# A change to a kernel

A Trainium2 kernel in Tile. Each change is traced through the code before it is run; then its result is given, and at the end why.

## The inputs

The reference program's inputs, by name, type and shape:

~~~text
x: float32 [16, 256, 32, 32]
L0_conv_w_proj: float32 [256, 768]
L0_conv_b_proj: float32 [768]
L0_conv_w_out: float32 [256, 256]
L0_conv_b_out: float32 [256]
L1_conv_gn1_w: float32 [256]
L1_conv_gn1_b: float32 [256]
L1_conv_gn2_w: float32 [256]
L1_conv_gn2_b: float32 [256]
L1_conv_qkv_w: float32 [768, 256]
L1_conv_proj_w: float32 [256, 256]
L1_conv_proj_b: float32 [256]
L1_conv_phys_bias: float32 [1, 8, 1, 1]
L1_conv_mlp_w1: float32 [1024, 256]
L1_conv_mlp_b1: float32 [1024]
L1_conv_mlp_w2: float32 [256, 1024]
L1_conv_mlp_b2: float32 [256]
~~~

## The kernel

This version passes the check below. Parts that the changes do not touch are left out, as marked.

~~~python
from contextlib import ExitStack
import concourse.bass as bass
import concourse.tile as tile
from concourse import mybir
from concourse.masks import make_identity
from concourse._compat import with_exitstack
F32 = mybir.dt.float32
I32 = mybir.dt.int32
AF = mybir.ActivationFunctionType
ALU = mybir.AluOpType
AX = mybir.AxisListType
P = 128
GROUPS = 32
EPS = 1e-5
HEADS0, D0 = 4, 64
HEADS1, D1 = 8, 32
TB = 512
HALF = P // 2
DEN_MAX = 1e25
DEN_MIN = 1e-20
class Later:
    def __init__(self):
        self.queue = []
    def after(self, steps, fn):
        self.queue.append([steps, fn])
    def tick(self):
        due = []
        for q in self.queue:
            q[0] -= 1
        due = [q for q in self.queue if q[0] <= 0]
        self.queue = [q for q in self.queue if q[0] > 0]
        for _, fn in due:
            fn()
    def flush(self):
        while self.queue:
            self.tick()
# ... lines 37 to 58 left out
):
    nc = tc.nc
    B, C, S = x.shape
    HID = mlp_w1T.shape[1]
    CC = C // P
    SB = S // P
    NT = S // TB
    HC = HID // P
    GSZ = C // GROUPS
    const = ctx.enter_context(tc.tile_pool(name="const", bufs=1))
    wp = const.tile([P, CC, 3, HEADS0, D0], F32, name="wp")
    for t in (1, 0, 2):
        for cc in range(CC):
            (nc.gpsimd if cc else nc.scalar).dma_start(
                wp[:, cc, t],
                w_proj[cc * P : (cc + 1) * P, :].rearrange(
                    "p (h t d) -> p t h d", t=3, d=D0
                )[:, t],
            )
    bp = b_proj.rearrange("(g i t d) -> i t d g", i=2, t=3, d=D0)
    bqk = const.tile([P, 3, HEADS0 // 2], F32, name="bqk")
    for i in range(2):
        for t in range(3):
            nc.gpsimd.dma_start(bqk[i * D0 : (i + 1) * D0, t, :], bp[i, t])
    pb = const.tile([P, HEADS1], F32, name="pb")
    nc.gpsimd.dma_start(pb, phys_bias.partition_broadcast(P))
    def load_vec(v, n, name):
        t = const.tile([P, n], F32, name=name)
        nc.gpsimd.dma_start(t, v.rearrange("(c p) -> p c", p=P))
        return t
    bo = load_vec(b_out, CC, "bo")
    g1w = load_vec(gn1_w, CC, "g1w")
    g1b = load_vec(gn1_b, CC, "g1b")
    g2w = load_vec(gn2_w, CC, "g2w")
    g2b = load_vec(gn2_b, CC, "g2b")
    pjb = load_vec(proj_b, CC, "pjb")
    m1b = load_vec(mlp_b1, HC, "m1b")
    m2b = load_vec(mlp_b2, CC, "m2b")
    def load_mat(w, name):
        k, n = w.shape
        t = const.tile([P, k // P, n], F32, name=name)
        nc.scalar.dma_start(t, w.rearrange("(c p) n -> p c n", p=P))
        return t
    wo = load_mat(w_out, "wo")
    wq = load_mat(qkv_wT, "wq")
    wpj = load_mat(proj_wT, "wpj")
    w1 = load_mat(mlp_w1T, "w1")
    w2 = load_mat(mlp_w2T, "w2")
    ident = const.tile([P, P], F32, name="ident")
    make_identity(nc, ident)
    gind = const.tile([P, P // GSZ], F32, name="gind")
    nc.vector.tensor_reduce(
        gind, ident.rearrange("p (g j) -> p g j", j=GSZ), AX.X, ALU.add
    )
    gavg = const.tile([P, P // GSZ, GSZ], F32, name="gavg")
    nc.vector.tensor_scalar(
        gavg,
        gind.unsqueeze(2).to_broadcast([P, P // GSZ, GSZ]),
        1.0 / GSZ,
        None,
        ALU.mult,
    )
    gavg = gavg.rearrange("p g j -> p (g j)")
    mhalf = const.tile([P, CC], F32, name="mhalf")
    nc.gpsimd.memset(mhalf, -0.5)
    ones = const.tile([P, D0], F32, name="ones")
    nc.gpsimd.memset(ones, 1.0)
    ebias = const.tile([P, HEADS1], F32, name="ebias")
    nc.scalar.activation(ebias, pb, AF.Exp)
    eones = const.tile([P, HEADS1, D1], F32, name="eones")
    nc.vector.tensor_copy(eones, ebias.unsqueeze(2).to_broadcast([P, HEADS1, D1]))
    bvo = const.tile([P, CC], F32, name="bvo")
    in_range = const.tile([P, 1], I32, name="in_range")
    with ExitStack() as first:
        first_pass(
            first, tc, x, out,
            dict(
                wp=wp, bqk=bqk, pb=pb, bo=bo, g1w=g1w, g1b=g1b, g2w=g2w,
                g2b=g2b, pjb=pjb, m1b=m1b, m2b=m2b, wo=wo, wq=wq, wpj=wpj, w1=w1,
                w2=w2, ident=ident, gavg=gavg, mhalf=mhalf, ones=ones, eones=eones,
                bvo=bvo,
                in_range=in_range,
            ),
        )
    good = nc.values_load(in_range[0:1, 0:1], min_val=0, max_val=1)
    with tc.If(good == 0):
        with ExitStack() as again:
            general_pass(
                again, tc, x, out,
                dict(
                    wp=wp, bqk=bqk, pb=pb, bo=bo, g1w=g1w, g1b=g1b, g2w=g2w,
                    g2b=g2b, pjb=pjb, m1b=m1b, m2b=m2b, wo=wo, wq=wq, wpj=wpj, w1=w1,
                    w2=w2, ident=ident, gavg=gavg, mhalf=mhalf, b_proj=b_proj,
                ),
            )
def first_pass(ctx, tc, x, out, k):
    nc = tc.nc
    B, C, S = x.shape
    CC, SB, NT = C // P, S // P, S // TB
    HC = k["w1"].shape[2] // P
    later = Later()
    act = ctx.enter_context(tc.tile_pool(name="act", bufs=1))
    work = ctx.enter_context(tc.tile_pool(name="work", bufs=2))
    small = ctx.enter_context(tc.tile_pool(name="small", bufs=2))
    ps_s = ctx.enter_context(
        tc.tile_pool(name="ps_s", bufs=1, space=bass.MemoryType.PSUM)
    )
    ps_a = ctx.enter_context(
        tc.tile_pool(name="ps_a", bufs=1, space=bass.MemoryType.PSUM)
    )
    dram = ctx.enter_context(
        tc.tile_pool(name="dram", bufs=4, space=bass.MemoryType.DRAM)
    )
    order, kept = [0, 1, 2], set()
    def use(n):
        order.remove(n)
        order.append(n)
    def wide(name, n=None):
        if n is None:
            n = next(m for m in order if m not in kept)
        use(n)
        return ps_s.tile([P, 2, TB], F32, tag=f"s{n}", name=name)
    def bank(name, n):
        return ps_a.tile([P, TB], F32, tag=f"b{n}", name=name)
    dsum, isum = (act.tile([P, 4 * TB // P], F32, name=n) for n in ("dsum", "isum"))
    for tot in (dsum, isum):
        nc.gpsimd.memset(tot, 0.0)
    def load_x(b):
        t = act.tile([P, CC, S], F32, tag="x", name=f"x_{b}", bufs=3)
        for cc in range(CC):
            nc.sync.dma_start(t[:, cc, :], x[b, cc * P : (cc + 1) * P, :])
        return t
    cols = [P]
    def product(o, w, r, **flags):
        for c0 in range(0, P, cols[0]):
            sl = slice(c0, c0 + cols[0])
            nc.tensor.matmul(o[sl], w[:, sl], r, **flags)
    def denominators(key, d, n, waits, then):
        w = 4 * TB // P
        spread = work.tile([P, w], F32, tag="spread", name=f"sp_{key}", bufs=2)
        row = dram.tile([4 * TB // n, n], F32, tag="row", name=f"row_{key}", bufs=4)
        full = work.tile([P, CC * TB], F32, tag="full", name=f"rd_{key}", bufs=1)[:, :n]
        nc.sync.dma_start(spread, d[::32].rearrange("p (a b) -> p a b", b=w))
        def invert():
            inverse = work.tile([P, w], F32, tag="inverse", name=f"inv_{key}", bufs=2)
            tc.keep_in_program_order(nc.vector.reciprocal(inverse, spread))
            nc.sync.dma_start(row.rearrange("r (a b) -> (r a) b", b=w), inverse)
            nc.gpsimd.tensor_add(dsum, dsum, spread)
            nc.gpsimd.tensor_add(isum, isum, inverse)
            num = P * n // (4 * TB)
            for r in range(P // num):
                nc.sync.dma_start(
                    full[r * num : (r + 1) * num], row[r].partition_broadcast(num)
                )
            later.after(waits[1], lambda: then(full))
        later.after(waits[0], invert)
    def den_copy(key, den):
        d = work.tile([P, TB], F32, tag="d", name=f"d_{key}", bufs=1)
        nc.scalar.copy(d, den)
        return d
    def attention_a(b, qT, kT, v, project):
        key, D, lag = f"a_{b}", D0, 2
        items = [(t, c) for t in range(NT) for c in range(CC)]
        units = [(i, kb) for i in range(len(items)) for kb in range(SB)]
        res = act.tile([P, CC, S], F32, tag="res", name=f"res_{key}")
        accs, held, sums = {}, {}, {}
        def scores(i, kb):
# ... lines 226 to 238 left out
            e = work.tile([P, 2, TB], F32, tag="e", name=f"e_{key}_{i}_{kb}", bufs=8)
            nc.scalar.activation(e, s, AF.Exp, scale=float(D) ** -0.5)
            return i, kb, e
        def weigh(i, kb, e):
            t, c = items[i]
            if kb == 0:
                if i % 2:
                    acc = wide(f"acc_{key}_{i}", 2)
                    accs[i] = [acc[:, h, :] for h in range(2)]
                else:
                    accs[i] = [bank(f"acc_{key}_{i}_{h}", h) for h in range(2)]
            for h in range(2):
                for g in range(2):
                    nc.tensor.matmul(
                        accs[i][h][g * D : (g + 1) * D, :],
                        v[h * HALF : (h + 1) * HALF, kb, c * 2 + g],
                        e[h * HALF : (h + 1) * HALF, g, :],
                        start=(kb == 0),
                        stop=(kb == SB - 1),
                    )
            if kb == 0:
                held[i] = e
                return
            if kb == 1:
                sums[i] = work.tile([P, 2, TB], F32, tag="es", name=f"es_{key}_{i}", bufs=4)
            nc.vector.tensor_add(sums[i], held[i] if kb == 1 else sums[i], e)
            if kb == SB - 1:
                r = res[:, c, t * TB : (t + 1) * TB]
                one, two = accs.pop(i)
                nc.scalar.copy(r, one)
                nc.vector.tensor_add(r, r, two)
                if i % 2:
                    kept.discard(2)
                if c == CC - 1:
                    later.after(1, lambda: normalise(t))
        def normalise(t):
            half = TB // 2
            den = wide(f"den_{key}_{t}")[:, 0, :]
            for c in range(CC):
                for g in range(2):
                    for h in range(2):
                        j = (2 * g + h) * 32
                        nc.tensor.matmul(
                            den[j : j + 32, c * half : (c + 1) * half],
                            k["ones"][:, :32],
                            sums[t * CC + c][:, g, h * half : (h + 1) * half],
                            start=True,
                            stop=True,
                        )
            denominators(
                f"{key}_{t}", den_copy(f"{key}_{t}", den), CC * TB,
                (2, 5) if t < NT - 1 else (1, 1),
                lambda full: scale(t, full),
            )
        def scale(t, full):
            r = res[:, :, t * TB : (t + 1) * TB]
            halves = [
                y.rearrange(form, c=CC, h=2)
                for y, form in ((r, "p c (h q) -> p c h q"), (full, "p (h c q) -> p c h q"))
            ]
            tc.keep_in_program_order(nc.vector.tensor_mul(halves[0], *halves))
            later.after(1 if t < NT - 1 else 4, lambda: project(t, res))
        cols[0] = 32
        pending = []
        for n, u in enumerate(units):
            pending.append(scores(*u))
            if n == len(units) - 1:
                break
            if n >= lag:
                weigh(*pending.pop(0))
            yield
        while pending:
            weigh(*pending.pop(0))
            if not pending:
                cols[0] = P
            yield
    def attention_b(b, qT, kT, v, project):
        key, D = f"b_{b}", D1
        G = P // D
        items = [(NT - 1, 0)]
        items += [(t, 0) for t in range(NT - 1)] + [(t, 1) for t in range(NT)]
        units = [(i, kb) for i in range(len(items)) for kb in range(0, SB, 2)]
        res, sums = {}, {}
        def scores(i, kb):
            t, c = items[i]
            es = []
            for m in range(2):
                if m == 0:
                    one, two = (bank(f"s_{key}_{i}_{kb}_{n}", n) for n in range(2))
                    tiles = [None, wide(f"s_{key}_{i}_{kb}_1")]
                    outs = [one, two, tiles[1][:, 0, :], tiles[1][:, 1, :]]
                else:
                    tiles = [wide(f"s_{key}_{i}_{kb + 1}_{n}") for n in range(2)]
                    outs = [tiles[g // 2][:, g % 2, :] for g in range(G)]
                for g in range(G):
                    for h in range(0, P, HALF):
# ... lines 335 to 342 left out
                for n in range(G // 2):
                    e = work.tile(
# ... lines 345 to 353 left out
        def add(i, kb, es, block):
            if kb == 0 and block == 0:
                sums[i] = [
                    work.tile([P, 2, TB], F32, tag="es", name=f"es_{key}_{i}_{n}", bufs=4)
                    for n in range(G // 2)
                ]
                return
            for n in range(G // 2):
                d = sums[i][n]
                ins = nc.vector.tensor_add(d, es[n] if kb == 0 else d, es[2 * block + n])
                if block:
                    tc.keep_in_program_order(ins)
        def weigh(i, kb, es):
            t, c = items[i]
            acc = bank(f"acc_{key}_{i}_{kb}", 0)
            for m in range(2):
                for g in range(G):
                    nc.tensor.matmul(
                        acc[g * D : (g + 1) * D, :],
                        v[:, kb + m, c * G + g],
                        es[2 * m + g // 2][:, g % 2, :],
                        start=(m == 0),
                        stop=(m == 1),
                    )
            if t not in res:
                res[t] = act.tile(
                    [P, CC, TB], F32, tag="res1" if t == NT - 1 else "res",
                    name=f"res_{key}_{t}",
                )
            r = res[t][:, c, :]
            if kb == 0:
                nc.scalar.copy(r, acc)
            else:
                nc.vector.tensor_add(r, r, acc)
            if kb == SB - 2:
                later.after(1, lambda: normalise(i, r, i == len(items) - 1))
        def normalise(i, r, last):
            t, c = items[i]
            den = bank(f"den_{key}_{i}", 1)
            for g in range(G):
                nc.tensor.matmul(
                    den[g * D : (g + 1) * D, :],
                    k["eones"][:, c * G + g],
                    sums[i][g // 2][:, g % 2, :],
                    start=True,
                    stop=True,
                )
            denominators(
                f"{key}_{i}", den_copy(f"{key}_{i}", den), TB,
                ((3, 5) if b + 1 < B else (1, 1)) if last else (1, 1),
                lambda full: scale(i, r, last, full),
            )
        def scale(i, r, last, full):
            t, c = items[i]
            tc.keep_in_program_order(nc.vector.tensor_mul(r, r, full))
            if c == CC - 1:
                wait = (10 if b + 1 < B else 1) if last else 1
                later.after(wait, lambda: project(t, res[t]))
        cols[0] = D
        pending = None
        for u in units:
            now = scores(*u)
            add(*now, 0)
            if pending:
                weigh(*pending)
            add(*now, 1)
            pending = now
            yield
        weigh(*pending)
        yield
        cols[0] = P
    def out_proj(key, w, nk, src, bias, xs, t, stats):
        ps = wide(f"{key}_{t}")
        for co in range(CC):
            for kc in range(nk):
                product(
                    ps[:, co, :],
                    w[:, kc, co * P : (co + 1) * P],
                    src(kc),
                    start=(kc == 0),
                    stop=(kc == nk - 1),
                )
        for co in range(CC):
            y = xs[:, co, t * TB : (t + 1) * TB]
            nc.vector.scalar_tensor_tensor(
                y, ps[:, co, :], bias[:, co : co + 1], y, ALU.add, ALU.add
            )
            if stats is not None:
                nc.vector.bn_stats(stats[:, co, t, :], y)
    def group_norm(key, src, stats, gw, gb, tag, out_tile, wait):
        st = {}
        def averages(name, src):
            ps = wide(name)
            if cols[0] == P:
                product(ps[:, 0, :CC], k["gavg"], src, start=True, stop=True)
                return [(slice(0, P), ps[:, 0, :CC])]
            halves = [slice(h, h + HALF) for h in range(0, P, HALF)]
            for n, sl in enumerate(halves):
                nc.tensor.matmul(
                    ps[sl, n, :CC], k["gavg"][sl, sl], src[sl], start=True, stop=True
                )
            return [(sl, ps[sl, n, :CC]) for n, sl in enumerate(halves)]
        def means():
            mv = small.tile([P, CC, 2], F32, tag="mv", name=f"mv_{key}")
            for cc in range(CC):
                nc.vector.bn_aggr(mv[:, cc, :], stats[:, cc].rearrange("p t k -> p (t k)"))
            mean_c = small.tile([P, CC], F32, tag="mean_c", name=f"mean_c_{key}")
            nc.vector.tensor_copy(mean_c, mv[:, :, 0])
            st.update(mv=mv, mean_c=mean_c)
            later.after(wait, variances)
        def variances():
            mean = small.tile([P, CC], F32, tag="mean", name=f"mean_{key}")
            for sl, ps in averages(f"gm_{key}", st["mean_c"]):
                nc.vector.tensor_copy(mean[sl], ps)
            dv = small.tile([P, CC], F32, tag="dv", name=f"dv_{key}")
            nc.vector.tensor_sub(dv, st["mean_c"], mean)
            nc.vector.tensor_mul(dv, dv, dv)
            tv = small.tile([P, CC], F32, tag="tv", name=f"tv_{key}")
            nc.vector.tensor_add(tv, dv, st["mv"][:, :, 1])
            st.update(mean=mean, tv=tv)
            later.after(1 if cols[0] == P else 2, apply)
        def apply():
            rstd = small.tile([P, CC], F32, tag="rstd", name=f"rstd_{key}")
            for sl, ps in averages(f"gv_{key}", st["tv"]):
                nc.vector.tensor_scalar(rstd[sl], ps, EPS, None, ALU.add)
            nc.gpsimd.tensor_tensor(rstd, rstd, k["mhalf"], ALU.pow)
            a = small.tile([P, CC], F32, tag="ga", name=f"ga_{key}")
            nc.vector.tensor_mul(a, rstd, gw)
            ma = small.tile([P, CC], F32, tag="gma", name=f"gma_{key}")
            nc.vector.tensor_mul(ma, st["mean"], a)
            c = small.tile([P, CC], F32, tag="gc", name=f"gc_{key}")
            nc.vector.tensor_sub(c, gb, ma)
            y = act.tile([P, CC, S], F32, tag=tag, name=f"gn_{key}")
            out_tile.append(y)
            for t in range(NT):
                sl = slice(t * TB, (t + 1) * TB)
                for cc in range(CC):
                    nc.vector.tensor_scalar(
                        y[:, cc, sl], src[:, cc, sl],
                        a[:, cc : cc + 1], c[:, cc : cc + 1], ALU.mult, ALU.add,
                    )
        means()
    def qkv(key, D, src, weights, b_qk, v_scale, qT, kT, v_dst):
        def qk(ch, which, t):
            ps = wide(f"qk_{key}_{ch}_{which}_{t}")[:, 0]
            for cc in range(CC):
                product(
                    ps,
                    weights(cc, which)[:, ch * P : (ch + 1) * P],
                    src[:, cc, t * TB : (t + 1) * TB],
                    start=(cc == 0),
                    stop=(cc == CC - 1),
                )
            d = (kT if which else qT)[:, ch, t * TB : (t + 1) * TB]
            if b_qk is None:
                nc.scalar.copy(d, ps)
            else:
                nc.scalar.activation(
                    d, ps, AF.Identity, bias=b_qk[:, which, ch : ch + 1]
                )
        def v(n):
            ps = wide(f"v_{key}_{n}")[:, 0]
            for i in range(2):
                sb = 2 * n + i
                for cc in range(CC):
                    product(
                        ps[:, i * C : (i + 1) * C],
                        src[:, cc, sb * P : (sb + 1) * P],
                        weights(cc, 2),
                        start=(cc == 0),
                        stop=(cc == CC - 1),
                    )
            d = v_dst[:, 2 * n : 2 * n + 2]
            ps = ps.rearrange("p (b h d) -> p b h d", b=2, d=D)
            if v_scale is None:
                nc.scalar.copy(d, ps)
            else:
                nc.vector.tensor_mul(
                    d, ps, v_scale.unsqueeze(1).to_broadcast([P, 2, C // D, D])
                )
        return (
            [
                lambda ch=ch, which=which, t=t: qk(ch, which, t)
                for ch in range(CC) for which in (1, 0) for t in range(NT)
            ],
            [lambda n=n: v(n) for n in range(SB // 2)],
        )
    def qkv_0(b, xb):
        q = act.tile([P, CC, S], F32, tag="q0", name=f"q0_{b}")
        kk = act.tile([P, CC, S], F32, tag="k0", name=f"k0_{b}")
        v = act.tile([P, SB, HEADS0, D0], F32, tag="v0", name=f"v0_{b}")
        return (q, kk, v), qkv(
            f"a{b}", D0, xb,
            lambda cc, which: k["wp"][:, cc, which].rearrange("p h d -> p (h d)"),
            k["bqk"], None, q, kk, v,
        )
    def qkv_1(b, xn):
        q = act.tile([P, CC, S], F32, tag="q1", name=f"q1_{b}")
        kk = act.tile([P, CC, S], F32, tag="k1", name=f"k1_{b}")
        v = act.tile([P, SB, HEADS1, D1], F32, tag="v1", name=f"v1_{b}")
        return (q, kk, v), qkv(
            f"b{b}", D1, xn,
            lambda cc, which: k["wq"][:, cc, which * C : (which + 1) * C],
            None, k["eones"], q, kk, v,
        )
    def attention_0(b, qkv_tiles, xb, norm):
        q, kk, v = qkv_tiles
        stats = small.tile([P, CC, NT, 6], F32, tag="st0", name=f"st0_{b}", bufs=2)
        def project(t, res):
            out_proj(
                f"o{b}", k["wo"], CC,
                lambda kc: res[:, kc, t * TB : (t + 1) * TB],
                k["bvo"], xb, t, stats,
            )
            if t == NT - 1:
                norm(stats)
        return attention_a(b, q, kk, v, project)
    def attention_1(b, qkv_tiles, xb, norm):
        q, kk, v = qkv_tiles
        stats = small.tile([P, CC, NT, 6], F32, tag="st1", name=f"st1_{b}", bufs=2)
        def project(t, res):
            out_proj(
                f"j{b}", k["wpj"], CC,
                lambda kc: res[:, kc, :],
                k["pjb"], xb, t, stats,
            )
            if t == NT - 1:
                norm(stats)
        return attention_b(b, q, kk, v, project)
    def mlp(b, xb, hn):
        gs = {}
        def hidden(t, hc):
            ps = wide(f"m1_{b}_{t}_{hc}")[:, 0, :]
            for cc in range(CC):
                nc.tensor.matmul(
                    ps,
                    k["w1"][:, cc, hc * P : (hc + 1) * P],
                    hn[0][:, cc, t * TB : (t + 1) * TB],
                    start=(cc == 0),
                    stop=(cc == CC - 1),
                )
            g = work.tile([P, TB], F32, tag="g", name=f"g_{b}_{t}_{hc}", bufs=16)
            nc.scalar.activation(g, ps, AF.Gelu, bias=k["m1b"][:, hc : hc + 1])
            gs[t, hc] = g
        def reduce(t, co, half):
            n = TB // 2
            ps = wide(f"m2_{b}_{t}_{co}_{half}")[:, 0, :n]
            for hc in range(HC):
                product(
                    ps,
                    k["w2"][:, hc, co * P : (co + 1) * P],
                    gs[t, hc][:, half * n : (half + 1) * n],
                    start=(hc == 0),
                    stop=(hc == HC - 1),
                )
            y = xb[:, co, t * TB + half * n : t * TB + (half + 1) * n]
            nc.vector.scalar_tensor_tensor(
                y, ps, k["m2b"][:, co : co + 1], y, ALU.add, ALU.add
            )
            if half:
                nc.sync.dma_start(
                    out[b, co * P : (co + 1) * P, t * TB : (t + 1) * TB],
                    xb[:, co, t * TB : (t + 1) * TB],
                )
        return (
            [lambda t=t, hc=hc: hidden(t, hc) for t in range(NT) for hc in range(HC)],
            [
                lambda t=t, co=co, half=half: reduce(t, co, half)
                for t in range(NT) for co in range(CC) for half in range(2)
            ],
        )
    def run(stage, fill=None):
        for n, _ in enumerate(stage):
            pieces = fill.get(n, ()) if fill else ()
            if n > last:
                run_pieces(pieces, False)
            later.tick()
            if n <= last:
                run_pieces(pieces, False)
    def run_pieces(pieces, tick=True):
        for piece in pieces:
            piece()
            if tick:
                later.tick()
    xs = {0: load_x(0)}
    tiles0, (first_qk, first_v) = qkv_0(0, xs[0])
    run_pieces(first_qk + first_v)
    def fold_bias():
        ps = wide("bvo")[:, 0, :]
        for co in range(CC):
            for kc in range(CC):
                nc.tensor.matmul(
                    ps[:, co : co + 1],
                    k["wo"][:, kc, co * P : (co + 1) * P],
                    k["bqk"][:, 2, kc : kc + 1],
                    start=(kc == 0),
                    stop=(kc == CC - 1),
                )
        nc.vector.tensor_add(k["bvo"], ps[:, :CC], k["bo"])
    later.after(2, fold_bias)
    hidden, outputs = [], []
    last = NT * CC * SB // 2 - 1
    for b in range(B):
        if b + 1 < B:
            xs[b + 1] = load_x(b + 1)
        xn = []
        run(
            attention_0(
                b, tiles0, xs[b],
                lambda st, b=b, xn=xn: group_norm(
                    f"g{b}", xs[b], st, k["g1w"], k["g1b"], "res", xn, 3
                ),
            )
        )
        first = []
        if b + 1 < B:
            tiles0, (first_qk, first_v) = qkv_0(b + 1, xs[b + 1])
            first = first_qk + first_v
        run_pieces(first if b == 0 else hidden)
        later.flush()
        tiles1, (qk, v) = qkv_1(b, xn[0])
        n = len(qk) // CC
        run_pieces(qk[:n] + v[:1])
        own = [v[1], qk[n], v[2], qk[n + 1], v[3], *qk[n + 2 :]]
        fill = {m: own[2 * m : 2 * m + 2] for m in range((len(own) + 1) // 2)}
        now, end = outputs, []
        if b == 0:
            first = []
        if b == B - 1:
            now, end = outputs[:4], outputs[4:]
        rest = [[piece] for piece in now]
        at = len(fill)
        if first:
            fill[at - 1] = fill[at - 1] + first[:1]
            fill[last + 1] = first[-1:]
            pairs = [first[1:4], first[4:7], first[7:9], first[9:-1]]
            for m, pair in enumerate(pairs):
                rest.insert(3 * m + 2, pair)
        for m, pieces in enumerate(rest):
            fill[at + m] = pieces
        hn = []
        run(
            attention_1(
                b, tiles1, xs[b],
                lambda st, b=b, hn=hn: group_norm(
                    f"h{b}", xs[b], st, k["g2w"], k["g2b"], "q1", hn,
                    4 if b + 1 < B else 2,
                ),
            ),
            fill,
        )
        run_pieces(end)
        hidden, outputs = mlp(b, xs[b], hn)
    later.flush()
    run_pieces(hidden + outputs)
    ok = small.tile([P, 2], F32, name="ok", bufs=1)
    for j, (what, most) in enumerate(((dsum, DEN_MAX), (isum, 1.0 / DEN_MIN))):
        top = small.tile([P, 1], F32, tag="top", name=f"top_{j}")
        nc.vector.tensor_reduce(top, what, AX.X, ALU.add)
        nc.vector.tensor_scalar(ok[:, j : j + 1], top, most, None, ALU.is_le)
    both = small.tile([P, 1], F32, name="both", bufs=1)
    nc.vector.tensor_mul(both, ok[:, 0:1], ok[:, 1:2])
    row = bank("ok_row", 0)
    nc.tensor.transpose(row[0:1, :P], both, k["ident"])
    least = small.tile([P, 1], F32, name="least", bufs=1)
    nc.vector.tensor_reduce(least[0:1], row[0:1, :P], AX.X, ALU.min)
    nc.vector.tensor_copy(k["in_range"][0:1], least[0:1])
def general_pass(ctx, tc, x, out, k):
    nc = tc.nc
    B, C, S = x.shape
    CC, SB, NT, QT = C // P, S // P, S // TB, TB // P
    HC = k["w1"].shape[2] // P
    act = ctx.enter_context(tc.tile_pool(name="g_act", bufs=1))
    work = ctx.enter_context(tc.tile_pool(name="g_work", bufs=2))
    small = ctx.enter_context(tc.tile_pool(name="g_small", bufs=2))
    ps_s = ctx.enter_context(
        tc.tile_pool(name="g_ps_s", bufs=2, space=bass.MemoryType.PSUM)
    )
    ps_m = ctx.enter_context(
        tc.tile_pool(name="g_ps_m", bufs=4, space=bass.MemoryType.PSUM)
    )
    bv = small.tile([P, HEADS0, D0], F32, name="bv", bufs=1)
# ... lines 736 to 739 left out
    pbs = small.tile([P, HEADS1], F32, name="pbs", bufs=1)
    nc.vector.tensor_scalar(pbs, k["pb"], float(D1) ** 0.5, None, ALU.mult)
    def mm_tile(name):
        return ps_m.tile([P, TB], F32, tag="mm", name=name)
    def attention(key, H, D, qA, kA, vA, scale, bias, resT):
        nb = H // qA.shape[1]
        per = P // D
        for t in range(NT):
            tb = slice(t * TB, (t + 1) * TB)
            for h in range(H):
                lo, sl = (h % nb) * 64, h // nb
                nm = small.tile([P, QT], F32, tag="nm", name=f"nm_{key}_{t}_{h}")
                for j in range(QT):
                    qb = t * QT + j
                    s = ps_s.tile([P, NT, TB], F32, tag="s", name=f"m_{key}_{t}_{h}_{j}")
# ... lines 755 to 778 left out
                for kb in range(SB):
                    s = ps_s.tile([P, NT, TB], F32, tag="s", name=f"w_{key}_{t}_{h}_{kb}")
# ... lines 781 to 787 left out
                    e = work.tile([P, TB], F32, tag="e", name=f"e_{key}_{t}_{h}_{kb}")
# ... lines 789 to 799 left out
                rden = work.tile([P, TB], F32, tag="rden", name=f"rden_{key}_{t}_{h}")
# ... lines 801 to 804 left out
                )
    def out_proj(key, w, nk, src, bias, xs, t, stats):
        for co in range(CC):
            ps = mm_tile(f"{key}_{t}_{co}")
            for kc in range(nk):
                nc.tensor.matmul(
                    ps,
                    w[:, kc, co * P : (co + 1) * P],
                    src(kc),
                    start=(kc == 0),
                    stop=(kc == nk - 1),
                )
            y = xs[:, co, t * TB : (t + 1) * TB]
            nc.vector.scalar_tensor_tensor(
                y, ps, bias[:, co : co + 1], y, ALU.add, ALU.add
            )
            if stats is not None:
                nc.vector.bn_stats(stats[:, co, t, :], y)
    def group_norm(key, src, stats, gw, gb):
        def tiny(name):
            return small.tile([P, CC], F32, tag=name, name=f"{name}_{key}")
        mv = small.tile([P, CC, 2], F32, tag="mv", name=f"mv_{key}")
        for cc in range(CC):
            nc.vector.bn_aggr(mv[:, cc, :], stats[:, cc].rearrange("p t k -> p (t k)"))
        mean_c, mean, dv, sq, tv = (tiny(n) for n in ("mean_c", "mean", "dv", "sq", "tv"))
        ve, rstd, a, ma, c = (tiny(n) for n in ("ve", "rstd", "a", "ma", "c"))
        nc.vector.tensor_copy(mean_c, mv[:, :, 0])
        ps = mm_tile(f"gm_{key}")
        nc.tensor.matmul(ps[:, :CC], k["gavg"], mean_c, start=True, stop=True)
        nc.vector.tensor_copy(mean, ps[:, :CC])
        nc.vector.tensor_sub(dv, mean_c, mean)
        nc.vector.tensor_mul(sq, dv, dv)
        nc.vector.tensor_add(tv, sq, mv[:, :, 1])
        ps2 = mm_tile(f"gv_{key}")
        nc.tensor.matmul(ps2[:, :CC], k["gavg"], tv, start=True, stop=True)
        nc.vector.tensor_scalar(ve, ps2[:, :CC], EPS, None, ALU.add)
        nc.gpsimd.tensor_tensor(rstd, ve, k["mhalf"], ALU.pow)
        nc.vector.tensor_mul(a, rstd, gw)
        nc.vector.tensor_mul(ma, mean, a)
        nc.vector.tensor_sub(c, gb, ma)
        y = act.tile([P, CC, S], F32, tag="gn", name=f"gn_{key}")
        for cc in range(CC):
            nc.vector.tensor_scalar(
                y[:, cc, :], src[:, cc, :],
                a[:, cc : cc + 1], c[:, cc : cc + 1], ALU.mult, ALU.add,
            )
        return y
    def qkv(key, H, D, src, weights, b_qk, b_v):
        nb, per = (1, 2) if D == 64 else (2, 4)
        qA = act.tile([P, H // nb, S], F32, tag="qA", name=f"qA_{key}")
        kA = act.tile([P, H // nb, S], F32, tag="kA", name=f"kA_{key}")
        vA = act.tile([P, SB, H, 2, D], F32, tag="vA", name=f"vA_{key}")
        for i in range(nb):
            nc.gpsimd.memset(kA[i * 64 + D : i * 64 + D + 1], 1.0)
        nc.gpsimd.memset(vA[:, :, :, 1, :], 1.0)
        for ch in range(CC):
            for which, dst in ((0, qA), (1, kA)):
                for t in range(NT):
                    ps = mm_tile(f"qk_{key}_{ch}_{which}_{t}")
                    for cc in range(CC):
                        nc.tensor.matmul(
                            ps,
                            weights(cc, which)[:, ch * P : (ch + 1) * P],
                            src[:, cc, t * TB : (t + 1) * TB],
                            start=(cc == 0),
                            stop=(cc == CC - 1),
                        )
                    for i in range(per):
                        h = ch * per + i
                        lo = (h % nb) * 64
                        d = dst[lo : lo + D, h // nb, t * TB : (t + 1) * TB]
                        p = ps[i * D : (i + 1) * D, :]
                        if b_qk is None:
                            nc.vector.tensor_copy(d, p)
                        else:
                            bias = b_qk[i * D : (i + 1) * D, which, ch : ch + 1]
                            nc.vector.tensor_scalar(d, p, bias, None, ALU.add)
        for sb in range(SB):
            ps = mm_tile(f"v_{key}_{sb}")
            for cc in range(CC):
                nc.tensor.matmul(
                    ps[:, :C],
                    src[:, cc, sb * P : (sb + 1) * P],
                    weights(cc, 2),
                    start=(cc == 0),
                    stop=(cc == CC - 1),
                )
            psv = ps[:, :C].rearrange("p (h d) -> p h d", d=D)
            if b_v is None:
                nc.vector.tensor_copy(vA[:, sb, :, 0, :], psv)
            else:
                nc.vector.tensor_tensor(vA[:, sb, :, 0, :], psv, b_v, ALU.add)
        return qA, kA, vA
    with tc.For_i(0, B, 1) as b:
        xb = act.tile([P, CC, S], F32, tag="x", name="gx")
# ... lines 900 to 902 left out
        res = act.tile([P, CC, S], F32, tag="res", name="gres")
        st = small.tile([P, CC, NT, 6], F32, tag="st", name="gst0")
# ... lines 905 to 919 left out
        res1 = act.tile([P, CC, S], F32, tag="res", name="gres1")
        st1 = small.tile([P, CC, NT, 6], F32, tag="st", name="gst1")
# ... lines 922 to 936 left out
        for t in range(NT):
            g = act.tile([P, HC, TB], F32, tag="g", name=f"gg_{t}")
# ... lines 939 to 955 left out
def kernel(**inputs):
# ... lines 957 to 962 left out
    B, C, H, W = x.shape
# ... lines 964 to 978 left out
    for name, a in given.items():
        a = _np.ascontiguousarray(a)
        arrays[f"in_{name}_dram"] = a
        args.append(nc.dram_tensor(f"in_{name}_dram", a.shape, _mybir.dt.from_np(a.dtype), kind="ExternalInput").ap())
    args.append(nc.dram_tensor("out_0_dram", (B, C, H * W), F32, kind="ExternalOutput").ap())
# ... lines 984 to 988 left out
~~~

## The check

Each version is built for the chip and then run in the instruction-level simulator with its race detector on. The run must end, and the outputs must be finite and agree with the reference within bounds. A version can fail by a data race, a semaphore race, a deadlock, NaN or inf, wrong values, a read of memory that it has not written, or a refusal by the build. The simulator fills memory that was never written with NaN and refuses most reads of bytes that still belong to an earlier tile. Tile gives a tile its slot at its first write; tiles of one tag take their slots in the order in which the code first writes them, while other ready work may be reordered; a deadlock over slots is found when the kernel is built.

## Change 1, to the kernel above

~~~diff
--- before.py
+++ after.py
@@ -75,13 +75,14 @@
                     "p (h t d) -> p t h d", t=3, d=D0
                 )[:, t],
             )
-    bp = b_proj.rearrange("(g i t d) -> i t d g", i=2, t=3, d=D0)
     bqk = const.tile([P, 3, HEADS0 // 2], F32, name="bqk")
-    for i in range(2):
-        for t in range(3):
-            nc.gpsimd.dma_start(bqk[i * D0 : (i + 1) * D0, t, :], bp[i, t])
     pb = const.tile([P, HEADS1], F32, name="pb")
-    nc.gpsimd.dma_start(pb, phys_bias.partition_broadcast(P))
+    ident = const.tile([P, P], F32, name="ident")
+    make_identity(nc, ident)
+    mhalf = const.tile([P, CC], F32, name="mhalf")
+    nc.gpsimd.memset(mhalf, -0.5)
+    ones = const.tile([P, D0], F32, name="ones")
+    nc.gpsimd.memset(ones, 1.0)
     def load_vec(v, n, name):
         t = const.tile([P, n], F32, name=name)
         nc.gpsimd.dma_start(t, v.rearrange("(c p) -> p c", p=P))
@@ -97,15 +98,24 @@
     def load_mat(w, name):
         k, n = w.shape
         t = const.tile([P, k // P, n], F32, name=name)
-        nc.scalar.dma_start(t, w.rearrange("(c p) n -> p c n", p=P))
+        weights.append((t, w.rearrange("(c p) n -> p c n", p=P)))
         return t
+    weights = []
     wo = load_mat(w_out, "wo")
     wq = load_mat(qkv_wT, "wq")
     wpj = load_mat(proj_wT, "wpj")
     w1 = load_mat(mlp_w1T, "w1")
     w2 = load_mat(mlp_w2T, "w2")
-    ident = const.tile([P, P], F32, name="ident")
-    make_identity(nc, ident)
+    def load_rest():
+        bp = b_proj.rearrange("(g i t d) -> i t d g", i=2, t=3, d=D0)
+        for t in (1, 0):
+            for i in range(2):
+                nc.sync.dma_start(bqk[i * D0 : (i + 1) * D0, t, :], bp[i, t])
+        nc.sync.dma_start(pb, phys_bias.partition_broadcast(P))
+        for i in range(2):
+            nc.sync.dma_start(bqk[i * D0 : (i + 1) * D0, 2, :], bp[i, 2])
+        for t, w in weights:
+            nc.sync.dma_start(t, w)
     gind = const.tile([P, P // GSZ], F32, name="gind")
     nc.vector.tensor_reduce(
         gind, ident.rearrange("p (g j) -> p g j", j=GSZ), AX.X, ALU.add
@@ -119,14 +129,11 @@
         ALU.mult,
     )
     gavg = gavg.rearrange("p g j -> p (g j)")
-    mhalf = const.tile([P, CC], F32, name="mhalf")
-    nc.gpsimd.memset(mhalf, -0.5)
-    ones = const.tile([P, D0], F32, name="ones")
-    nc.gpsimd.memset(ones, 1.0)
     ebias = const.tile([P, HEADS1], F32, name="ebias")
-    nc.scalar.activation(ebias, pb, AF.Exp)
     eones = const.tile([P, HEADS1, D1], F32, name="eones")
-    nc.vector.tensor_copy(eones, ebias.unsqueeze(2).to_broadcast([P, HEADS1, D1]))
+    def exp_bias():
+        nc.scalar.activation(ebias, pb, AF.Exp)
+        nc.vector.tensor_copy(eones, ebias.unsqueeze(2).to_broadcast([P, HEADS1, D1]))
     bvo = const.tile([P, CC], F32, name="bvo")
     in_range = const.tile([P, 1], I32, name="in_range")
     with ExitStack() as first:
@@ -136,7 +143,7 @@
                 wp=wp, bqk=bqk, pb=pb, bo=bo, g1w=g1w, g1b=g1b, g2w=g2w,
                 g2b=g2b, pjb=pjb, m1b=m1b, m2b=m2b, wo=wo, wq=wq, wpj=wpj, w1=w1,
                 w2=w2, ident=ident, gavg=gavg, mhalf=mhalf, ones=ones, eones=eones,
-                bvo=bvo,
+                bvo=bvo, load_rest=load_rest, exp_bias=exp_bias,
                 in_range=in_range,
             ),
         )
@@ -170,6 +177,7 @@
         tc.tile_pool(name="dram", bufs=4, space=bass.MemoryType.DRAM)
     )
     order, kept = [0, 1, 2], set()
+    handed = []
     def use(n):
         order.remove(n)
         order.append(n)
@@ -180,14 +188,27 @@
         return ps_s.tile([P, 2, TB], F32, tag=f"s{n}", name=name)
     def bank(name, n):
         return ps_a.tile([P, TB], F32, tag=f"b{n}", name=name)
+    aside = []
+    def single(name):
+        return bank(name, aside.pop()) if aside else wide(name)[:, 0, :]
     dsum, isum = (act.tile([P, 4 * TB // P], F32, name=n) for n in ("dsum", "isum"))
     for tot in (dsum, isum):
         nc.gpsimd.memset(tot, 0.0)
     def load_x(b):
         t = act.tile([P, CC, S], F32, tag="x", name=f"x_{b}", bufs=3)
-        for cc in range(CC):
-            nc.sync.dma_start(t[:, cc, :], x[b, cc * P : (cc + 1) * P, :])
+        n = S if b else TB
+        for s0 in range(0, S, n):
+            for cc in range(CC):
+                nc.sync.dma_start(
+                    t[:, cc, s0 : s0 + n], x[b, cc * P : (cc + 1) * P, s0 : s0 + n]
+                )
         return t
+    def keep_warm(what, n):
+        ps = bank("warm", 1)
+        for _ in range(n):
+            nc.tensor.matmul(
+                ps[:, : what.shape[1]], what[:, :P], what, start=True, stop=True
+            )
     cols = [P]
     def product(o, w, r, **flags):
         for c0 in range(0, P, cols[0]):
@@ -268,12 +289,13 @@
                 nc.scalar.copy(r, one)
                 nc.vector.tensor_add(r, r, two)
                 if i % 2:
-                    kept.discard(2)
+                    later.after(2, lambda: kept.discard(2))
                 if c == CC - 1:
-                    later.after(1, lambda: normalise(t))
+                    later.after(2 if t < NT - 1 else 1, lambda: normalise(t))
         def normalise(t):
             half = TB // 2
-            den = wide(f"den_{key}_{t}")[:, 0, :]
+            both = wide(f"den_{key}_{t}")
+            den = both[:, 0, :]
             for c in range(CC):
                 for g in range(2):
                     for h in range(2):
@@ -290,6 +312,8 @@
                 (2, 5) if t < NT - 1 else (1, 1),
                 lambda full: scale(t, full),
             )
+            if t == 0 and handed:
+                handed.pop()(lambda co: both[:, co, :], (1, 0))
         def scale(t, full):
             r = res[:, :, t * TB : (t + 1) * TB]
             halves = [
@@ -297,7 +321,8 @@
                 for y, form in ((r, "p c (h q) -> p c h q"), (full, "p (h c q) -> p c h q"))
             ]
             tc.keep_in_program_order(nc.vector.tensor_mul(halves[0], *halves))
-            later.after(1 if t < NT - 1 else 4, lambda: project(t, res))
+            if t == NT - 1:
+                later.after(4, lambda: project(t, res)())
         cols[0] = 32
         pending = []
         for n, u in enumerate(units):
@@ -311,6 +336,11 @@
             weigh(*pending.pop(0))
             if not pending:
                 cols[0] = P
+                co_parts = project(0, res)
+                co_parts(cos=(0,))
+                yield
+                co_parts(cos=(1,))
+                break
             yield
     def attention_b(b, qT, kT, v, project):
         key, D = f"b_{b}", D1
@@ -389,6 +419,7 @@
                 later.after(1, lambda: normalise(i, r, i == len(items) - 1))
         def normalise(i, r, last):
             t, c = items[i]
+            at_end = last and b == B - 1
             den = bank(f"den_{key}_{i}", 1)
             for g in range(G):
                 nc.tensor.matmul(
@@ -398,17 +429,29 @@
                     start=True,
                     stop=True,
                 )
+            if at_end:
+                full = work.tile([P, CC * TB], F32, tag="full", name="rd_end", bufs=1)
+                nc.vector.reciprocal(full[:, :TB], den)
+                scale(i, r, last, full[:, :TB])
+                for tot, what in ((dsum, den), (isum, full[:, :TB])):
+                    part = small.tile([P, 1], F32, tag="part", name="part")
+                    nc.vector.tensor_reduce(part, what, AX.X, ALU.add)
+                    nc.gpsimd.tensor_add(tot[:, :1], tot[:, :1], part)
+                return
             denominators(
                 f"{key}_{i}", den_copy(f"{key}_{i}", den), TB,
-                ((3, 5) if b + 1 < B else (1, 1)) if last else (1, 1),
+                (3, 5) if last else (1, 1),
                 lambda full: scale(i, r, last, full),
             )
         def scale(i, r, last, full):
             t, c = items[i]
             tc.keep_in_program_order(nc.vector.tensor_mul(r, r, full))
             if c == CC - 1:
-                wait = (10 if b + 1 < B else 1) if last else 1
-                later.after(wait, lambda: project(t, res[t]))
+                issue = project(t, res[t])
+                if last and b + 1 < B:
+                    handed.append(issue)
+                else:
+                    later.after(1, issue)
         cols[0] = D
         pending = None
         for u in units:
@@ -422,25 +465,42 @@
         weigh(*pending)
         yield
         cols[0] = P
-    def out_proj(key, w, nk, src, bias, xs, t, stats):
-        ps = wide(f"{key}_{t}")
-        for co in range(CC):
-            for kc in range(nk):
-                product(
-                    ps[:, co, :],
-                    w[:, kc, co * P : (co + 1) * P],
-                    src(kc),
-                    start=(kc == 0),
-                    stop=(kc == nk - 1),
-                )
-        for co in range(CC):
-            y = xs[:, co, t * TB : (t + 1) * TB]
-            nc.vector.scalar_tensor_tensor(
-                y, ps[:, co, :], bias[:, co : co + 1], y, ALU.add, ALU.add
-            )
-            if stats is not None:
+    def out_proj(key, w, src, bias, xs, t, stats, then):
+        todo = list(range(CC))
+        def issue(outs=None, cos=range(CC)):
+            apart = outs is None and cols[0] == P
+            if apart:
+                outs = lambda co: bank(f"{key}_{t}_{co}", co)
+            elif outs is None:
+                both = wide(f"{key}_{t}")
+                outs = lambda co: both[:, co, :]
+            ps = {}
+            def leave(co):
+                y = xs[:, co, t * TB : (t + 1) * TB]
+                nc.vector.scalar_tensor_tensor(
+                    y, ps[co], bias[:, co : co + 1], y, ALU.add, ALU.add
+                )
                 nc.vector.bn_stats(stats[:, co, t, :], y)
-    def group_norm(key, src, stats, gw, gb, tag, out_tile, wait):
+                todo.remove(co)
+            for co in cos:
+                ps[co] = outs(co)
+                for kc in range(CC):
+                    product(
+                        ps[co],
+                        w[:, kc, co * P : (co + 1) * P],
+                        src(kc),
+                        start=(kc == 0),
+                        stop=(kc == CC - 1),
+                    )
+                if apart:
+                    leave(co)
+            if not apart:
+                for co in cos:
+                    leave(co)
+            if not todo and then:
+                then()
+        return issue
+    def group_norm(key, src, stats, gw, gb, tag, out_tile, wait, at_end=False):
         st = {}
         def averages(name, src):
             ps = wide(name)
@@ -465,6 +525,8 @@
             mean = small.tile([P, CC], F32, tag="mean", name=f"mean_{key}")
             for sl, ps in averages(f"gm_{key}", st["mean_c"]):
                 nc.vector.tensor_copy(mean[sl], ps)
+            if at_end:
+                keep_warm(k["ident"], 4)
             dv = small.tile([P, CC], F32, tag="dv", name=f"dv_{key}")
             nc.vector.tensor_sub(dv, st["mean_c"], mean)
             nc.vector.tensor_mul(dv, dv, dv)
@@ -476,6 +538,8 @@
             rstd = small.tile([P, CC], F32, tag="rstd", name=f"rstd_{key}")
             for sl, ps in averages(f"gv_{key}", st["tv"]):
                 nc.vector.tensor_scalar(rstd[sl], ps, EPS, None, ALU.add)
+            if at_end:
+                keep_warm(k["ident"], 10)
             nc.gpsimd.tensor_tensor(rstd, rstd, k["mhalf"], ALU.pow)
             a = small.tile([P, CC], F32, tag="ga", name=f"ga_{key}")
             nc.vector.tensor_mul(a, rstd, gw)
@@ -495,7 +559,7 @@
         means()
     def qkv(key, D, src, weights, b_qk, v_scale, qT, kT, v_dst):
         def qk(ch, which, t):
-            ps = wide(f"qk_{key}_{ch}_{which}_{t}")[:, 0]
+            ps = single(f"qk_{key}_{ch}_{which}_{t}")
             for cc in range(CC):
                 product(
                     ps,
@@ -512,7 +576,7 @@
                     d, ps, AF.Identity, bias=b_qk[:, which, ch : ch + 1]
                 )
         def v(n):
-            ps = wide(f"v_{key}_{n}")[:, 0]
+            ps = single(f"v_{key}_{n}")
             for i in range(2):
                 sb = 2 * n + i
                 for cc in range(CC):
@@ -560,25 +624,21 @@
         q, kk, v = qkv_tiles
         stats = small.tile([P, CC, NT, 6], F32, tag="st0", name=f"st0_{b}", bufs=2)
         def project(t, res):
-            out_proj(
-                f"o{b}", k["wo"], CC,
+            return out_proj(
+                f"o{b}", k["wo"],
                 lambda kc: res[:, kc, t * TB : (t + 1) * TB],
-                k["bvo"], xb, t, stats,
-            )
-            if t == NT - 1:
-                norm(stats)
+                k["bvo"], xb, t, stats, (lambda: norm(stats)) if t == NT - 1 else None,
+            )
         return attention_a(b, q, kk, v, project)
     def attention_1(b, qkv_tiles, xb, norm):
         q, kk, v = qkv_tiles
         stats = small.tile([P, CC, NT, 6], F32, tag="st1", name=f"st1_{b}", bufs=2)
         def project(t, res):
-            out_proj(
-                f"j{b}", k["wpj"], CC,
+            return out_proj(
+                f"j{b}", k["wpj"],
                 lambda kc: res[:, kc, :],
-                k["pjb"], xb, t, stats,
-            )
-            if t == NT - 1:
-                norm(stats)
+                k["pjb"], xb, t, stats, (lambda: norm(stats)) if t == NT - 1 else None,
+            )
         return attention_b(b, q, kk, v, project)
     def mlp(b, xb, hn):
         gs = {}
@@ -635,9 +695,14 @@
             piece()
             if tick:
                 later.tick()
+    nothing = work.tile([P, TB], F32, tag="d", name="nothing", bufs=1)
+    nc.vector.memset(nothing, 0.0)
+    keep_warm(nothing, 3)
     xs = {0: load_x(0)}
+    k["load_rest"]()
     tiles0, (first_qk, first_v) = qkv_0(0, xs[0])
     run_pieces(first_qk + first_v)
+    k["exp_bias"]()
     def fold_bias():
         ps = wide("bvo")[:, 0, :]
         for co in range(CC):
@@ -674,13 +739,20 @@
         tiles1, (qk, v) = qkv_1(b, xn[0])
         n = len(qk) // CC
         run_pieces(qk[:n] + v[:1])
-        own = [v[1], qk[n], v[2], qk[n + 1], v[3], *qk[n + 2 :]]
+        def early(piece):
+            aside.append(0)
+            piece()
+        own = [lambda: early(v[1]), qk[n], v[2], qk[n + 1], v[3], *qk[n + 2 :]]
         fill = {m: own[2 * m : 2 * m + 2] for m in range((len(own) + 1) // 2)}
         now, end = outputs, []
         if b == 0:
             first = []
         if b == B - 1:
-            now, end = outputs[:4], outputs[4:]
+            now, end = outputs[:5], outputs[5:]
+        if not first:
+            fill = {0: own[:2], 1: own[2:3], 2: own[3:5], 3: own[5:6], 4: own[6:]}
+            fill.update({5 + 2 * m: [piece] for m, piece in enumerate(now)})
+            now = []
         rest = [[piece] for piece in now]
         at = len(fill)
         if first:
@@ -697,7 +769,7 @@
                 b, tiles1, xs[b],
                 lambda st, b=b, hn=hn: group_norm(
                     f"h{b}", xs[b], st, k["g2w"], k["g2b"], "q1", hn,
-                    4 if b + 1 < B else 2,
+                    4 if b + 1 < B else 2, b == B - 1,
                 ),
             ),
             fill,
~~~

### Trace

1. Hunks in order.
 - Constants: `bqk`, `pb` loads move into `load_rest`; `ident`, `mhalf`, `ones` move up.
 - `load_mat` queues (tile, source) pairs; `load_rest` issues them on sync.
 - `ebias`/`eones` computed in `exp_bias`.
 - `handed`, `aside`, `single`, chunked `load_x`, `keep_warm` (PSUM tag b1).
 - attention_a: `kept.discard(2)` and `normalise(0)` after 2 ticks; a handed projection in the `both` tile; `project(0)` at the stage's end.
 - attention_b: `at_end` path (tags `full`, `part`), hand-over.
 - `out_proj` returns `issue`; banks b0/b1 when `cols[0] == P`.
 - group_norm: warm matmuls. qkv: `single`.
 - Main: `nothing` (tag `d`), `load_rest`, `exp_bias`, new `fill`.
 Left out in part: attention_a, attention_b and scores, including the line that adds 2 to `kept`.

2. Moved writers. The first reader of `bqk` is the Identity activation in `qkv_0`'s `qk`, issued by `run_pieces(first_qk + first_v)`. `k["load_rest"]()` precedes it. `fold_bias` reads `bqk[:, 2, ...]` and `wo`, both written in `load_rest`. `pb` is read in `exp_bias`, called later still. `eones` is first read by `qkv_1`'s v and attention_b's `normalise`, both after `exp_bias`. `weights = []` precedes the first `load_mat` call. `gind` reads `ident` after `make_identity`. All six bqk quarters (t 1, 0, 2 by i 0, 1) are written.

3. Warm-up. `nothing` is memset over [128, 512], then `what[:, :P]` and `what` feed an fp32 matmul of N=512 into one bank: legal. With `ident`, N=128. Tag `d` has one slot; `den_copy` takes it after the matmuls read it. The b1 tiles are written by the PE alone, in order.

4. Is `handed` filled before it is taken? With NT=2, CC=2 and SB=8 (so that `last` is 15), attention_b has 16 units and 17 yields. The last weigh is before yield 16, and its tick runs `normalise`. Waits 3 and 5 put `scale`, hence `handed.append(issue)`, about eight ticks on, near n=7 of the next attention_a. There item 1 ends with unit 15, weighed at n=17; `normalise(0)` is due two ticks later, in tick 18. So `handed` holds one entry, and for b=0 the `and handed` test skips it.

5. Does the handed projection clobber the denominators? `den = both[:, 0, :]` is read by `den_copy` before `handed.pop()(...)`. The products then write co=1 first and co=0 second. The co=0 write follows the copy's read in the same tile, so Tile adds the WAR wait. The `leave` calls read each half after its matmuls, and no slot change is involved.

6. Is `hn` filled before `hidden` runs? `run_pieces(... hidden)` comes before `later.flush()`, so an empty `hn` would raise at `hn[0]`. The handed issue is for t=NT-1 (the last item is (1, 1)); it empties `todo` and calls `norm`. `means` is in tick 18, `variances` four later in 22, `apply` two later in 24 since `cols[0]` is 32. Attention_a yields 34 times, so `hn` is filled in time. Its y tag `q1` replaces `q1_b`, whose scores are all traced.

7. Deferred `project(0, res)`. `normalise(0)` at tick 18, invert at 20, `scale(0)` at 25; `co_parts` at step 33 therefore reads scaled values. `cols[0] = P` precedes it, so `bank(..., 0)` then `bank(..., 1)` are used. Those tags last held item 2's accumulators, already copied to `res`; item 3 is in s2. The tick between the two runs `normalise(1)` with s2 still kept, leaving s0 and s1 for its `wide`. `project(1)` comes 1+1+4 ticks later, after co=1, so `norm` sees both t columns of `stats`. `fold_bias` has written `bvo` by then.

8. Late discard. Item 1's discard fires at tick 18, ahead of `normalise` because it is queued first, and well before item 3's units start at 24. The unseen `kept.add` remains unverified, but item 3's discard, two ticks after its weigh, lands in the following pieces, which choose among the other two tiles meanwhile.

9. New `fill` for an empty `first`. `own` has 7 pieces: v1, qk4, v2, qk5, v3, qk6, qk7. Fill 0 gives v1, qk4; 1 gives v2; 2 gives qk5, v3; 3 gives qk6; 4 gives qk7. The weigh at n=2 reads v blocks 2-3 (v1, fill 0); n=3 reads 4-5 (v2, fill 1); n=4 reads 6-7 (v3, fill 2). Channel 1 is first needed by item 2 at n=8. All precede their readers.

10. Does `res` tag rotation survive a piece moved to fill 4? `gn_g{b}` sits in `res` and qk7 reads it. The next tile of that tag, `res_b_.._0`, is first written when unit 4 is weighed, at n=5. Fill 4 runs after yield 4 and before n=5, so every reader is traced before the new first write. One step later would have put a reader behind the slot change; here no cycle forms.

11. `early(v[1])` appends 0, and `single` pops it at once, giving b0 after unit 0's scores and before unit 1's. The PE waits only for earlier exps, whose `e` slots (four of eight) are available. `v` and `early` are called within their own iteration. The bank tile is [128, 512] and takes both 256-column writes.

12. At-end path. `normalise` writes den on all 128 partitions, VectorE takes the reciprocal from PSUM into SBUF `full`: one PSUM input, legal. Item 2's `full` reader is traced three ticks after its normalise, before item 3 ends four units on. `part` goes to GpSimd from SBUF only. The totals now count replicated rows, but each partition is still compared with 1e25 and 1e20, so healthy data stay in range. The projection runs one tick later, during `run_pieces(end)` with three pieces, with `cols[0] == P`: b1 waits for the reduce of den. That reduce depends on no later PE work. Warm matmuls take b1 afterwards, and `flush` fills `hn` before the final hidden pieces.

13. Outputs in the last iteration: `now` has five pieces at keys 5, 7, 9, 11, 13, all below 17; `end` has the other three. Each of the eight runs once. Chunked `load_x` writes columns 0-511 and 512-1023 for both cc, so x is complete. Small-pool growth is a few padded columns.

14. Weighing. No step found a fault. The riskiest access is the write of `res_b_.._0` over `gn_g{b}`, closed by `4: own[6:]` running before unit 4 is weighed; next is the handed projection over den, closed by `den_copy` tracing its read first. What stays open is the printed gap around `kept` and scores. The forecast is a pass.

Verdict before the run: it passes the check (chance of passing: 80 in 100).

### Result

The version passed the check.

## Why change 1 passed

A near version deadlocked:

~~~text
DeadlockException: Deadlock detected!
Tile x_3_3690 (needed by I-3691, InstDMACopy from kernel.py::202) is waiting for a slot of tag 'x' of pool 'act' (bufs=3); all of that tag's slots are held by x_0_132, x_1_210, x_2_1695.
Tile res_b_0_0_1137 (needed by I-1138, InstTensorCopy from kernel.py::415) is waiting for a slot of tag 'res' of pool 'act' (bufs=1); all of that tag's slots are held by gn_g0_757.
Tile s_b_0_1_4_0_1160 (needed by I-1163, InstMatmult from kernel.py::366) is waiting for a slot of tag 'b0' of pool 'ps_a' (bufs=1); all of that tag's slots are held by acc_b_0_1_0_1128.
[cut]
~~~

From that version to this one:

~~~diff
--- before.py
+++ after.py
@@ -751,6 +751,6 @@
             now, end = outputs[:5], outputs[5:]
         if not first:
-            fill = {m: [piece] for m, piece in enumerate(own[::2] + own[1::2])}
-            fill.update({len(own) + 2 * m: [piece] for m, piece in enumerate(now)})
+            fill = {0: own[:2], 1: own[2:3], 2: own[3:5], 3: own[5:6], 4: own[6:]}
+            fill.update({5 + 2 * m: [piece] for m, piece in enumerate(now)})
             now = []
         rest = [[piece] for piece in now]
~~~

The riskiest place is the one-slot tag `res`. `gn_g0` sits in it, every `qkv_1` piece reads it, and attention_b's `res_b_0_0` takes the slot next.

The units run four per item, so item 1's first unit is unit 4. Its `weigh` runs in trip 5, where `nc.scalar.copy(r, acc)` is the first write of `res_b_0_0`. `fill[4]` runs after yield 4, and `4: own[6:]` puts the last reader there. All readers of `gn_g0` are therefore traced before that write.

The near version ordered the pieces `own[::2] + own[1::2]`, one per step: v1, v2, v3, qk7, qk4, qk5, qk6 at keys 0 to 6. So qk5 and qk6 read `gn_g0` behind the copy. The message shows that copy (I-1138) waiting for a slot held by `gn_g0_757`, and `s_b_0_1_4_0_1160`, unit 6's score tile, waiting for `b0`, held by `acc_b_0_1_0_1128`, which the copy must read. Likely the cycle closes through qk6: it is traced after unit 6's scores and takes a wide PSUM tag that they use too. The wait of `x_3` looks like a consequence.

The deciding rule comes from the check's description: a tile gets its slot at its first write, and one tag's first writes follow code order. The message agrees.

On a chip. No chip run of this version is shown, and a pass in the simulator leaves that open.

The trace in hindsight. Step 10 decided it: it named `gn_g{b}` against `res_b_.._0` and said that "One step later would have put a reader behind the slot change", which is what the near version did.

Step 12 is false in "three ticks after its normalise": with waits `(1, 1)` the reader of `full` is traced two ticks after it, in tick 14 against tick 12. Item 3's normalise is in tick 16, so the conclusion stands.

Step 8 leaned on the unprinted addition to `kept`; the simulator pass settles that doubt for the check.

To carry over. When pieces that read a tile of a one-slot tag are redistributed over the steps of a pipelined stage, find the step that first writes the tag's next tile and check that every reader of the old one is placed before it.
